# A change to a kernel

A Trainium2 kernel in Tile for eight cores. Each change is traced through the code before it is run; then its result is given, and at the end why.

## The inputs

From the reference program:

~~~python
kernel_name = 'mk_conv_seq_d2_conv_nchw256_cc1be4'
~~~

The reference program's inputs, by name, type and shape, before any split over the cores:

~~~text
x: bfloat16 [32, 256, 32, 32]
L0_conv_Wg: bfloat16 [128, 256]
L0_conv_bg: bfloat16 [128]
L0_conv_Wth: bfloat16 [128, 256]
L0_conv_bth: bfloat16 [128]
L0_conv_Wph: bfloat16 [128, 256]
L0_conv_bph: bfloat16 [128]
L0_conv_Ww: bfloat16 [256, 128]
L0_conv_bw: bfloat16 [256]
L0_conv_gamma: bfloat16 [256]
L0_conv_beta: bfloat16 [256]
L1_conv_weights: bfloat16 [256, 256, 3, 3]
L1_conv_gamma: bfloat16 [256]
L1_conv_beta: bfloat16 [256]
~~~

## The kernel

This version passes the check below.

~~~python
import math
import ml_dtypes
import numpy as np
from concourse import mybir
from concourse.libnrt import (
    PhysicalAddress,
    get_dma_mask_from_physical,
    logical_to_physical_core_id,
)
BF16 = mybir.dt.bfloat16
F16 = mybir.dt.float16
F32 = mybir.dt.float32
AF = mybir.ActivationFunctionType
ALU = mybir.AluOpType
ET = mybir.EngineType
AX = mybir.AxisListType
GROUPS = [list(range(8))]
J = 4
HW = 1024
PW = 34
EPS = 1e-5
G = 4
DIRECT = 2
NPIX = 32 * HW
O_X = 0
O_U = 16384
O_YP = 28672
O_ZZ = 36864
O_REC = 53248
O_P = 36864
O_TH = 69632
O_PH = 73728
O_G = 77824
O_YN = 84064
O_SGN = 90112
O_HS = 99328
O_UP = 108544
O_RAW = 117760
O_A = 127232
O_WY = 136576
O_V = 153664
O_YC = 153664
O_ZERO = 157760
def input_shard_spec():
    return {"x": (("core_a", "core_b", "hbm"), None, None, None)}
def kernel(tc, ins, outs):
    nc = tc.nc
    out = outs[0]
    x_in = ins["x"]
    eye = np.eye(128, dtype=np.float32)
    identb_d = nc.inline_tensor(eye.astype(ml_dtypes.bfloat16), name="c_identb")
    with (
        tc.sbuf_pool(name="misc", bufs=1) as misc,
        tc.sbuf_pool(name="main", bufs=1) as main,
    ):
        xt = [main.tile([128, 2, HW], BF16, name=f"x{j}", offset=O_X + j * 4096) for j in range(J)]
        wsm = misc.tile([128, 3, 256], BF16, name="wsm")
        ww = misc.tile([128, 2, 128], BF16, name="ww")
        identb = misc.tile([128, 128], BF16, name="identb")
        identh = misc.tile([128, 128], F16, name="identh")
        vecb = misc.tile([128, 16], BF16, name="vecb")
        vec = misc.tile([128, 16], F32, name="vec")
        raw = [main.tile([128, 2304], BF16, name=f"raw{h}", offset=O_RAW + h * 4608) for h in range(2)]
        def xview(j):
            return x_in[j].rearrange("(k p) h w -> p k (h w)", p=128)
        nc.scalar.dma_start(out=identb[:], in_=identb_d[:, :])
        for i, n in enumerate(("L0_conv_Wth", "L0_conv_Wph", "L0_conv_Wg")):
            nc.scalar.dma_start(out=wsm[:, i, :], in_=ins[n][:, :])
        for k in range(2):
            nc.sync.dma_start(out=xt[0][:, k, :], in_=xview(0)[:, k, :])
        with nc.allow_non_contiguous_dma("small vectors"):
            for c, n in ((0, "L0_conv_bth"), (1, "L0_conv_bph"), (2, "L0_conv_bg")):
                nc.gpsimd.dma_start(out=vecb[:, c : c + 1], in_=ins[n].rearrange("(p o) -> p o", o=1))
        nc.scalar.dma_start(out=ww[:], in_=ins["L0_conv_Ww"].rearrange("(k p) c -> p k c", p=128))
        nc.sync.dma_start(out=xt[1][:], in_=xview(1))
        wv = ins["L1_conv_weights"].rearrange("(k p) i a b -> k p (i a b)", p=128)
        for h in range(2):
            nc.sync.dma_start(out=raw[h][:], in_=wv[h])
        nc.sync.dma_start(out=xt[2][:], in_=xview(2))
        nc.sync.dma_start(out=xt[3][:], in_=xview(3))
        with nc.allow_non_contiguous_dma("small vectors"):
            for c, n in ((4, "L0_conv_gamma"), (6, "L0_conv_beta")):
                nc.sync.dma_start(out=vecb[:, c : c + 2], in_=ins[n].rearrange("(k p) -> p k", p=128))
            for c, n in ((8, "L1_conv_gamma"), (12, "L1_conv_beta")):
                for half in range(2):
                    nc.sync.dma_start(
                        out=vecb[half * 64 : half * 64 + 64, c : c + 4], in_=ins[n].rearrange("(g p) -> p g", p=64)
                    )
        nc.vector.tensor_copy(vec[:, 0:3], vecb[:, 0:3])
        nc.vector.tensor_copy(identh[:], identb[:])
        mhalf = misc.tile([128, 2], F32, name="mhalf")
        nc.gpsimd.memset(mhalf[:], -0.5)
        st1 = misc.tile([128, 2, 8, 6], F32, name="st1")
        mv1 = misc.tile([128, 2, 2], F32, name="mv1")
        rcv1 = misc.tile([128, 8, 4], F32, name="rcv1")
        gl1 = misc.tile([128, 2, 2], F32, name="gl1")
        s1 = misc.tile([128, 2], F32, name="s1")
        t1 = misc.tile([128, 2], F32, name="t1")
        tmp1 = misc.tile([128, 2], F32, name="tmp1")
        nm1 = misc.tile([128, 2], F32, name="nm1")
        asum = misc.tile([128, 2], F32, name="asum")
        asg = misc.tile([128, 4], F32, name="asg")
        en = misc.tile([128, 4], F32, name="en")
        acc = misc.tile([128, G, 12], F32, name="acc")
        nc.gpsimd.memset(acc[:], 0.0)
        rsall = misc.tile([128, J, 8, 1], F32, name="rsall")
        inr = misc.tile([128, 2], F32, name="inr")
        inrb = misc.tile([128, 2], BF16, name="inrb")
        ones = misc.tile([128, 1], BF16, name="ones")
        flag = misc.tile([1, 1], mybir.dt.int32, name="flag")
        nc.gpsimd.memset(ones[:], 1.0)
        W1 = misc.tile([128, 2, 3, 64], BF16, name="W1")
        wT = misc.tile([128, 6, 128], BF16, name="wT")
        wwT = misc.tile([128, 2, 128], BF16, name="wwT")
        wy = [main.tile([128, 2, HW], F16, name=f"wy{j}", offset=O_WY + j * 4096) for j in range(J)]
        U = main.tile([128, 2, 12, 256], BF16, name="U", offset=O_U)
        sgn = [main.tile([128, 9, 256], BF16, name=f"sgn{h}", offset=O_SGN + h * 4608) for h in range(2)]
        hs = [main.tile([128, 9, 256], BF16, name=f"hs{h}", offset=O_HS + h * 4608) for h in range(2)]
        up = [main.tile([128, 2, 3, 256], BF16, name=f"up{h}", offset=O_UP + h * 3072) for h in range(2)]
        e02 = main.tile([128, 2, 3, 256], BF16, name="e02", offset=O_UP + 6144)
        def sign_weights(h, part):
            isl = slice(part * 128, part * 128 + 128)
            nc.scalar.activation(
                sgn[h][:, :, isl].rearrange("p t i -> p i t"),
                raw[h][:].rearrange("p (i t) -> p i t", t=9)[:, isl], AF.Sign,
            )
        def abs_weights(h):
            nc.vector.tensor_reduce(asum[:, h : h + 1], raw[h][:], AX.X, ALU.add, apply_absolute_value=True)
        def prep_weights(h):
            nc.gpsimd.tensor_scalar_mul(hs[h][:], sgn[h][:], 0.5)
            nc.gpsimd.tensor_tensor(e02[:, h], hs[h][:, 0:3], hs[h][:, 6:9], ALU.add)
            nc.gpsimd.tensor_tensor(up[h][:, 0], e02[:, h], hs[h][:, 3:6], ALU.add)
            nc.gpsimd.tensor_tensor(up[h][:, 1], e02[:, h], hs[h][:, 3:6], ALU.subtract)
        def utrans(ps_tile, h, k, grp, eng):
            pt = ps_tile(BF16, 1024)
            for e in range(6):
                kk, kx = grp * 2 + e // 3, e % 3
                isl = slice(k * 128, (k + 1) * 128)
                if kk == 0:
                    src = sgn[h][:, kx, isl]
                elif kk == 3:
                    src = sgn[h][:, 6 + kx, isl]
                else:
                    src = up[h][:, kk - 1, kx, isl]
                nc.tensor.transpose(pt[:, e * 128 : (e + 1) * 128], src, identb[:])
            dst = U[:, k, grp * 6 : grp * 6 + 6, h * 128 : (h + 1) * 128]
            srcp = pt[:, :768].rearrange("p (e o) -> p e o", o=128)
            if eng == "v":
                nc.vector.tensor_copy(dst, srcp)
            else:
                nc.scalar.copy(dst, srcp)
        def w1trans(ps_tile):
            pt = ps_tile(BF16, 1024)
            for k in range(2):
                for kx in range(3):
                    e = k * 3 + kx
                    nc.tensor.transpose(
                        pt[:, e * 64 : e * 64 + 64], sgn[0][0:64, 3 + kx, k * 128 : (k + 1) * 128], identb[0:64, 0:64]
                    )
            nc.vector.tensor_copy(W1[:].rearrange("p a b c -> p (a b c)"), pt[:, :384])
        with tc.psum_pool(name="psA", bufs=1) as psA:
            def mm(dtype=F32, n=512):
                return psA.tile([128, n], dtype, name="mm", tag="mm", bufs=4)
            zero = main.tile([128, 512], BF16, name="zero", offset=O_ZERO)
            nc.vector.memset(zero[:], 0.0)
            def warm(n):
                ps = mm()
                for _ in range(n):
                    nc.tensor.matmul(ps[:], zero[:, :128], zero[:], start=True, stop=True)
            th, ph, gT, P, yn = {}, {}, {}, {}, {}
            def wtrans():
                pw = mm(BF16, 1024)
                for i in range(3):
                    for k in range(2):
                        q = i * 2 + k
                        nc.tensor.transpose(
                            pw[:, q * 128 : (q + 1) * 128], wsm[:, i, k * 128 : (k + 1) * 128], identb[:]
                        )
                nc.vector.tensor_copy(wT[:].rearrange("p a b -> p (a b)"), pw[:, :768])
            def wwtrans():
                pw = mm(BF16, 1024)
                for k in range(2):
                    nc.tensor.transpose(pw[:, k * 128 : (k + 1) * 128], ww[:, k, :], identb[:])
                nc.vector.tensor_copy(wwT[:].rearrange("p a b -> p (a b)"), pw[:, :256])
            def project(j, wi, n):
                d = ph if wi else th
                if n == 0:
                    o = (O_PH if wi else O_TH) + j % 2 * 2048
                    d[j] = main.tile([128, HW], F16, name=f"{'ph' if wi else 'th'}{j}", offset=o)
                ps = mm()
                for k in range(2):
                    nc.tensor.matmul(
                        ps[:], wT[:, wi * 2 + k, :], xt[j][:, k, n * 512 : (n + 1) * 512],
                        start=(k == 0), stop=(k == 1),
                    )
                dsl = d[j][:, n * 512 : (n + 1) * 512]
                if wi == 0:
                    nc.scalar.activation(dsl, ps[:], AF.Identity, bias=vec[:, 0:1])
                else:
                    nc.vector.tensor_scalar_add(dsl, ps[:], vec[:, 1:2])
            def project_g(j, q):
                if q == 0:
                    gT[j] = main.tile([128, 8, 129], F16, name=f"g{j}", offset=O_G + j % 3 * 2080)
                    nc.gpsimd.memset(gT[j][:, :, 128:129], 1.0)
                ps = mm()
                for t in range(4):
                    m = q * 4 + t
                    for k in range(2):
                        nc.tensor.matmul(
                            ps[:, t * 128 : (t + 1) * 128], xt[j][:, k, m * 128 : (m + 1) * 128], wT[:, 4 + k, :],
                            start=(k == 0), stop=(k == 1),
                        )
                nc.vector.tensor_copy(
                    gT[j][:, q * 4 : q * 4 + 4, :128], ps[:].rearrange("p (t c) -> p t c", c=128)
                )
            def qkv(j):
                return [
                    lambda: project(j, 1, 0), lambda: project(j, 0, 0), lambda: project(j, 0, 1),
                    lambda: project(j, 1, 1), lambda: project_g(j, 0), lambda: project_g(j, 1),
                ]
            def ftile(j, m):
                if m == 0:
                    P[j] = main.tile([128, 8, HW], F16, name=f"P{j}", offset=O_P + (j % 2) * 16384)
                ps = psA.tile([128, HW], F32, name="f", tag="f", bufs=2)
                for n in range(2):
                    nc.tensor.matmul(
                        ps[:, n * 512 : (n + 1) * 512], ph[j][:, m * 128 : (m + 1) * 128],
                        th[j][:, n * 512 : (n + 1) * 512], start=True, stop=True,
                    )
                nc.scalar.activation(P[j][:, m, :], ps[:], AF.Exp)
            ypsum = {}
            def ytile(j, t):
                if t == 0:
                    yn[j] = main.tile([128, 8, 128], F16, name=f"yn{j}", offset=O_YN + (j % 2) * 2048)
                if t % 2 == 0:
                    ypsum[j] = mm()
                ps = ypsum[j]
                o = (t % 2) * 129
                for m in range(8):
                    nc.tensor.matmul(
                        ps[:, o : o + 129], P[j][:, m, t * 128 : (t + 1) * 128], gT[j][:, m, :],
                        start=(m == 0), stop=(m == 7),
                    )
                if t % 2 == 1:
                    v = ps[:, :258].rearrange("p (t c) -> p t c", c=129)
                    rs = rsall[:, j, t - 1 : t + 1, :]
                    nc.vector.reciprocal(rs, v[:, :, 128:129])
                    nc.vector.tensor_tensor(
                        yn[j][:, t - 1 : t + 1, :], v[:, :, :128], rs.broadcast_to([128, 2, 128]), ALU.mult
                    )
            yc = {}
            def ytrans(j, n):
                pt = mm(F16, 1024)
                for t in range(4):
                    nc.tensor.transpose(pt[:, t * 128 : (t + 1) * 128], yn[j][:, n * 4 + t, :], identh[:])
                yc[j, n] = main.tile([128, 512], F16, name=f"yc{j}{n}", offset=O_YC + (j * 2 + n) % 4 * 1024)
                nc.vector.tensor_scalar_add(yc[j, n][:], pt[:, :512], vec[:, 2:3])
            def wyout(j, n):
                for h in range(2):
                    ps = mm()
                    nc.tensor.matmul(ps[:], wwT[:, h, :], yc[j, n][:], start=True, stop=True)
                    nc.vector.bn_stats(st1[:, h, j * 2 + n, :], ps[:])
                    nc.scalar.copy(wy[j][:, h, n * 512 : (n + 1) * 512], ps[:])
            def in_range():
                r = rsall[:].rearrange("p a b c -> p (a b c)")
                junk = misc.tile([128, J * 8], BF16, name="junk")
                nc.vector.tensor_scalar(
                    junk[:], r, 1.0 / 60000.0, 0.0, ALU.is_ge, ALU.add, accum_out=inr[:, 0:1])
                nc.vector.tensor_scalar(
                    junk[:], r, 1.0 / 64.0, 0.0, ALU.is_le, ALU.add, accum_out=inr[:, 1:2])
                nc.vector.tensor_copy(inrb[:], inr[:])
            def set_flag():
                ps = mm()
                for c in range(2):
                    nc.tensor.matmul(ps[0:1, 0:1], inrb[:, c : c + 1], ones[:], start=(c == 0), stop=(c == 1))
                nc.vector.tensor_scalar(flag[:], ps[0:1, 0:1], float(2 * 128 * J * 8), None, ALU.not_equal)
            def local_stats():
                for h in range(2):
                    nc.vector.bn_aggr(mv1[:, h, :], st1[:, h, :, :].rearrange("p a b -> p (a b)"))
                nc.vector.tensor_tensor(tmp1[:], mv1[:, :, 0], mv1[:, :, 0], ALU.mult)
                nc.vector.tensor_tensor(mv1[:, :, 1], tmp1[:], mv1[:, :, 1], ALU.add)
            def unsafe():
                return nc.values_load(flag[:], min_val=0, max_val=1) != 0
            def safe_attention(j):
                o = 158784
                thf = main.tile([128, HW], F32, name=f"thf{j}", offset=o)
                phf = main.tile([128, HW], F32, name=f"phf{j}", offset=o + 4096)
                Ps = main.tile([128, HW], F16, name=f"Ps{j}", offset=o + 8192)
                PT = main.tile([128, 8, 128], F16, name=f"PT{j}", offset=o + 10240)
                gs = main.tile([128, 8, 128], F16, name=f"gs{j}", offset=o + 12288)
                ys = main.tile([128, 8, 128], F16, name=f"ys{j}", offset=o + 14336)
                ycs = main.tile([128, 512], F16, name=f"ycs{j}", offset=o + 16384)
                mx = misc.tile([128, 3], F32, name="mx", tag="mx", bufs=1)
                for wi, d in ((0, thf), (1, phf)):
                    for n in range(2):
                        nsl = slice(n * 512, (n + 1) * 512)
                        ps = mm()
                        for k in range(2):
                            nc.tensor.matmul(
                                ps[:], wT[:, wi * 2 + k, :], xt[j][:, k, nsl], start=(k == 0), stop=(k == 1)
                            )
                        nc.vector.tensor_scalar_add(d[:, nsl], ps[:], vec[:, wi : wi + 1])
                for q in range(2):
                    ps = mm()
                    for t in range(4):
                        m = q * 4 + t
                        for k in range(2):
                            nc.tensor.matmul(
                                ps[:, t * 128 : (t + 1) * 128], xt[j][:, k, m * 128 : (m + 1) * 128],
                                wT[:, 4 + k, :], start=(k == 0), stop=(k == 1),
                            )
                    nc.vector.tensor_copy(gs[:, q * 4 : q * 4 + 4, :], ps[:].rearrange("p (t c) -> p t c", c=128))
                for t in range(8):
                    ps = psA.tile([128, HW], F32, name="f", tag="f", bufs=2)
                    for n in range(2):
                        nsl = slice(n * 512, (n + 1) * 512)
                        nc.tensor.matmul(
                            ps[:, nsl], thf[:, t * 128 : (t + 1) * 128], phf[:, nsl], start=True, stop=True
                        )
                    nc.vector.tensor_reduce(mx[:, 0:1], ps[:], AX.X, ALU.max)
                    nc.vector.tensor_scalar_mul(mx[:, 0:1], mx[:, 0:1], -1.0)
                    nc.scalar.activation(Ps[:], ps[:], AF.Exp, bias=mx[:, 0:1], accum_out=mx[:, 1:2])
                    pt = mm(F16, 1024)
                    for m in range(8):
                        nc.tensor.transpose(
                            pt[:, m * 128 : (m + 1) * 128], Ps[:, m * 128 : (m + 1) * 128], identh[:]
                        )
                    nc.vector.tensor_copy(PT[:].rearrange("p a b -> p (a b)"), pt[:])
                    py = mm()
                    for m in range(8):
                        nc.tensor.matmul(py[:, :128], PT[:, m, :], gs[:, m, :], start=(m == 0), stop=(m == 7))
                    nc.vector.reciprocal(mx[:, 2:3], mx[:, 1:2])
                    nc.vector.tensor_scalar_mul(ys[:, t, :], py[:, :128], mx[:, 2:3])
                for n in range(2):
                    pt = mm(F16, 1024)
                    for t in range(4):
                        nc.tensor.transpose(pt[:, t * 128 : (t + 1) * 128], ys[:, n * 4 + t, :], identh[:])
                    nc.vector.tensor_scalar_add(ycs[:], pt[:, :512], vec[:, 2:3])
                    for h in range(2):
                        ps = mm()
                        nc.tensor.matmul(ps[:], wwT[:, h, :], ycs[:], start=True, stop=True)
                        nc.vector.bn_stats(st1[:, h, j * 2 + n, :], ps[:])
                        nc.scalar.copy(wy[j][:, h, n * 512 : (n + 1) * 512], ps[:])
            with tc.manual_schedule(engines={ET.PE, ET.Activation, ET.DVE}):
                warm(8)
                wtrans()
                warm(4)
                for piece in qkv(0)[:4]:
                    piece()
                fill = qkv(0)[4:] + [wwtrans] + qkv(1) + [lambda: abs_weights(0), lambda: abs_weights(1)]
                for m in range(8):
                    ftile(0, m)
                    for piece in fill[:2] if m < 4 else fill[:1]:
                        piece()
                    fill = fill[2 if m < 4 else 1 :]
                assert not fill
                for j in range(J):
                    fill = {t: [] for t in range(9)}
                    if j > 0:
                        fill[0].append(lambda: ytrans(j - 1, 1))
                        fill[1].append(lambda: wyout(j - 1, 1))
                    fill[4].append(lambda: ytrans(j, 0))
                    fill[5].append(lambda: wyout(j, 0))
                    if j + 2 < J:
                        for t, piece in enumerate(qkv(j + 2)):
                            fill[t + 2].append(piece)
                    if j < 2:
                        fill[2].append(lambda: sign_weights(j, 0))
                        fill[6].append(lambda: sign_weights(j, 1))
                        fill[7].append(lambda: prep_weights(j))
                    if j == 2:
                        for q in range(4):
                            fill[q + 4].append(lambda q=q: utrans(mm, 0, q // 2, q % 2, "v"))
                        fill[6].append(lambda: w1trans(mm))
                    for t in range(8):
                        if j + 1 < J - 1:
                            ftile(j + 1, t)
                        elif j + 1 < J and t < 4:
                            ftile(j + 1, 2 * t)
                            ftile(j + 1, 2 * t + 1)
                        ytile(j, t)
                        for piece in fill[t]:
                            piece()
                ytrans(J - 1, 1)
                in_range()
                utrans(mm, 1, 0, 0, "s")
                wyout(J - 1, 1)
                set_flag()
                local_stats()
                for q in range(1, 4):
                    utrans(mm, 1, q // 2, q % 2, "s")
                warm(12)
                with tc.If(unsafe(), preferred_fallthrough_block=False):
                    for j in range(J):
                        safe_attention(j)
                    local_stats()
            nc.vector.tensor_copy(vec[:, 4:16], vecb[:, 4:16])
            nc.vector.tensor_scalar_mul(vec[:, 4:6], vec[:, 4:6], math.sqrt(8.0))
            nc.vector.tensor_scalar_mul(vec[:, 8:12], vec[:, 8:12], math.sqrt(NPIX))
            with tc.collective(replica_groups=GROUPS, shared_outs=[rcv1[:]], sems=48) as cc:
                inc = cc.remote_dma_broadcast_einops(
                    rcv1[:], mv1[:].rearrange("p a b -> p (a b)"), remote_sem=cc.sems[0], repeat="R p f -> S p R f"
                )
                cc.wait_inc(cc.sems[0], inc, acquire=[rcv1[:]])
            with nc.allow_non_contiguous_dma("small vectors"):
                for half in range(2):
                    for q in range(2):
                        nc.sync.dma_start(
                            out=asg[half * 64 : half * 64 + 64, q::2], in_=asum[q * 64 : q * 64 + 64, :]
                        )
            nc.gpsimd.tensor_scalar_mul(asg[:], asg[:], 1.0 / (2304.0 * math.sqrt(EPS * NPIX)))
            nc.gpsimd.tensor_tensor(asg[:], asg[:], asg[:], ALU.mult)
            nc.vector.tensor_reduce(
                gl1[:].rearrange("p a b -> p (a b)"), rcv1[:].rearrange("p r f -> p f r"), AX.X, ALU.add
            )
            nc.vector.tensor_scalar_mul(nm1[:], gl1[:, :, 0], -0.125)
            nc.vector.tensor_tensor(tmp1[:], nm1[:], gl1[:, :, 0], ALU.mult)
            nc.vector.tensor_tensor(tmp1[:], tmp1[:], gl1[:, :, 1], ALU.add)
            nc.vector.tensor_scalar(tmp1[:], tmp1[:], 0.0, 8.0 * EPS, ALU.max, ALU.add)
            nc.gpsimd.tensor_tensor(tmp1[:], tmp1[:], mhalf[:], ALU.pow)
            nc.vector.tensor_tensor(s1[:], tmp1[:], vec[:, 4:6], ALU.mult)
            nc.vector.tensor_tensor(t1[:], nm1[:], s1[:], ALU.mult)
            nc.vector.tensor_tensor(t1[:], t1[:], vec[:, 6:8], ALU.add)
        V = {}
        at = {}
        for j in range(J):
            for k in range(2):
                o = (O_A if j < 2 else O_RAW) + (j % 2 * 2 + k) * 2336
                at[j, k] = main.tile([128, PW * PW], BF16, name=f"a{j}{k}", offset=o)
                nc.gpsimd.memset(at[j, k][:], 0.0)
        rec = main.tile([128, 12, 7, 512], BF16, name="rec", offset=O_REC)
        zz = main.tile([128, G, J, 512], BF16, name="zz", offset=O_ZZ)
        with tc.psum_pool(name="psB", bufs=1) as psB:
            def bank():
                return psB.tile([128, 512], F32, name="M", tag="M", bufs=8)
            def aview(j, k):
                return at[j, k][:].rearrange("p (h w) -> p h w", w=PW)
            def residual(j, k):
                vt = misc.tile([128, HW], F16, name="vt", tag="vt", bufs=2)
                nc.vector.tensor_scalar(vt[:], wy[j][:, k, :], s1[:, k : k + 1], t1[:, k : k + 1], ALU.mult, ALU.add)
                z = xt[j][:, k, :]
                nc.vector.tensor_tensor(z, vt[:], z, ALU.add)
                nc.scalar.activation(aview(j, k)[:, 1:33, 1:33], z.rearrange("p (h w) -> p h w", w=32), AF.Sign)
                for half in range(2):
                    for q in range(2):
                        nc.sync.dma_start(
                            out=zz[half * 64 : half * 64 + 64, k * 2 + q, j, :],
                            in_=xt[j][q * 64 : q * 64 + 64, k, half * 512 : half * 512 + 512],
                        )
            def wino_in(j, k):
                if k == 0:
                    V[j] = main.tile([128, 2, 4, 16, PW], BF16, name=f"V{j}", offset=O_V + j * 8704)
                a = aview(j, k)
                d = [a[:, i : i + 31 : 2, :] for i in range(4)]
                nc.vector.tensor_tensor(V[j][:, k, 1], d[1], d[2], ALU.add)
                nc.vector.tensor_tensor(V[j][:, k, 2], d[2], d[1], ALU.subtract)
                nc.vector.tensor_tensor(V[j][:, k, 0], d[0], d[2], ALU.subtract)
                nc.gpsimd.tensor_tensor(V[j][:, k, 3], d[1], d[3], ALU.subtract)
            def ypt(g, j):
                return main.tile([128, 512], F16, name=f"yp{g}{j}", offset=O_YP + (g % 2) * 4096 + j * 1024)
            yp = {}
            def conv_direct(g, j):
                assert g == 0
                ps = bank()
                i = 0
                for k in range(2):
                    a = aview(j, k)
                    for ky in range(3):
                        for kx in range(3):
                            w = W1[:, k, kx, :] if ky == 1 else U[:, k, (9 if ky else 0) + kx, 0:64]
                            for half in range(2):
                                nc.tensor.matmul(
                                    ps[half * 64 : half * 64 + 64, :], w,
                                    a[:, half * 16 + ky : half * 16 + ky + 16, kx : kx + 32],
                                    start=(i == 0), stop=(i == 17), tile_position=(0, 64 * half),
                                )
                            i += 1
                y = yp[g, j] = ypt(g, j)
                nc.scalar.activation(y[:], ps[:], AF.Copy, accum_out=acc[:, g, 2 * j : 2 * j + 1])
                sq = misc.tile([128, 512], F16, name="sq", tag="sq", bufs=1)
                nc.scalar.activation(sq[:], ps[:], AF.Square, accum_out=acc[:, g, 8 + j : 9 + j])
            M, c1 = {}, {}
            def conv_pe(g, j):
                for pair in ((1, 2), (0, 3)):
                    ps = bank()
                    for o, kk in enumerate(pair):
                        M[g, j, kk] = ps[:, o * 256 : o * 256 + 256]
                        i = 0
                        for k in range(2):
                            for kx in range(3):
                                for half in range(2):
                                    nc.tensor.matmul(
                                        ps[half * 64 : half * 64 + 64, o * 256 : o * 256 + 256],
                                        U[:, k, kk * 3 + kx, g * 64 : g * 64 + 64],
                                        V[j][:, k, kk, half * 8 : half * 8 + 8, kx : kx + 32],
                                        start=(i == 0), stop=(i == 5), tile_position=(0, 64 * half),
                                    )
                                i += 1
                    if pair == (1, 2):
                        c1[g, j] = misc.tile([128, 512], F16, name="c1", tag="c1", bufs=3)
                        nc.scalar.copy(c1[g, j][:], ps[:])
            def conv_out(g, j):
                c = c1[g, j]
                ca = misc.tile([128, 512], F16, name="ca", tag="ca", bufs=1)
                y = yp[g, j] = ypt(g, j)
                yv = y[:].rearrange("p (t r w) -> p t r w", r=2, w=32)
                def r8(ap):
                    return ap.rearrange("p (t w) -> p t w", w=32)
                nc.vector.tensor_tensor(ca[:, :256], c[:, :256], c[:, 256:], ALU.add)
                nc.vector.tensor_tensor(ca[:, 256:], c[:, :256], c[:, 256:], ALU.subtract)
                nc.vector.scalar_tensor_tensor(
                    yv[:, :, 0, :], r8(ca[:, :256]), 0.0, r8(M[g, j, 0]), ALU.add, ALU.add,
                    accum_out=acc[:, g, 2 * j : 2 * j + 1],
                )
                nc.vector.scalar_tensor_tensor(
                    yv[:, :, 1, :], r8(ca[:, 256:]), 0.0, r8(M[g, j, 3]), ALU.add, ALU.subtract,
                    accum_out=acc[:, g, 2 * j + 1 : 2 * j + 2],
                )
                sq = misc.tile([128, 512], F16, name="sq", tag="sq", bufs=1)
                nc.scalar.activation(sq[:], y[:], AF.Square, accum_out=acc[:, g, 8 + j : 9 + j])
            phase = tc.manual_schedule(engines={ET.PE, ET.Activation, ET.DVE})
            phase.__enter__()
            for j in range(3):
                residual(j, 0)
                residual(j, 1)
            conv_direct(0, 0)
            nc.vector.reciprocal(en[:], asg[:])
            residual(3, 0)
            residual(3, 1)
            conv_direct(0, 1)
            for j in (2, 3, 0, 1):
                wino_in(j, 0)
                wino_in(j, 1)
            conv_pe(0, 2)
            conv_pe(0, 3)
            conv_out(0, 2)
            conv_out(0, 3)
            for g in range(G):
                rcv2 = misc.tile([128, 2, 8, 12], F32, name=f"rcv2{g}")
                gl2 = misc.tile([128, 2], F32, name=f"gl2{g}")
                tm2 = misc.tile([128, 2], F32, name=f"tm2{g}")
                s2 = misc.tile([128, 1], F32, name=f"s2{g}")
                t2 = misc.tile([128, 1], F32, name=f"t2{g}")
                slots = [(g * 4 + j) % 12 for j in range(J)]
                with tc.collective(
                    replica_groups=GROUPS, shared_outs=[rcv2[:]], sems=1, stream="stats"
                ) as cc:
                    inc = 0
                    for dst in range(2):
                        for src in range(2):
                            inc += cc.remote_dma_broadcast_einops(
                                rcv2[dst * 64 : dst * 64 + 64, src], acc[src * 64 : src * 64 + 64, g, :],
                                remote_sem=cc.sems[0], repeat="R p f -> S p R f",
                            )
                    cc.wait_inc(cc.sems[0], inc, acquire=[rcv2[:]])
                if g + 1 < G:
                    conv_pe(g + 1, 0)
                if 0 < g < G - 1:
                    conv_pe(g + 1, 1)
                    conv_out(g + 1, 0)
                nc.vector.tensor_reduce(
                    gl2[:, 0:1], rcv2[:, :, :, 0:8].rearrange("p a r f -> p (a r) f"), AX.XY, ALU.add
                )
                nc.vector.tensor_reduce(
                    gl2[:, 1:2], rcv2[:, :, :, 8:12].rearrange("p a r f -> p (a r) f"), AX.XY, ALU.add
                )
                nc.vector.tensor_scalar_mul(tm2[:, 0:1], gl2[:, 0:1], -1.0 / NPIX)
                nc.vector.scalar_tensor_tensor(
                    tm2[:, 1:2], tm2[:, 0:1], gl2[:, 0:1], gl2[:, 1:2], ALU.mult, ALU.add
                )
                nc.vector.tensor_scalar(tm2[:, 1:2], tm2[:, 1:2], 0.0, en[:, g : g + 1], ALU.max, ALU.add)
                nc.gpsimd.tensor_tensor(tm2[:, 1:2], tm2[:, 1:2], mhalf[:, 0:1], ALU.pow)
                nc.vector.tensor_tensor(s2[:], tm2[:, 1:2], vec[:, 8 + g : 9 + g], ALU.mult)
                nc.vector.scalar_tensor_tensor(
                    t2[:], tm2[:, 0:1], s2[:], vec[:, 12 + g : 13 + g], ALU.mult, ALU.add
                )
                with tc.collective(
                    replica_groups=GROUPS, shared_outs=[tm2[:]] + [rec[:, s] for s in slots], sems=2 * J + 2, stream="ship", alternate_barrier_sems=True
                ) as cc:
                    for j in range(J):
                        vb = misc.tile([128, 512], BF16, name="vb", tag="vb", bufs=2)
                        if j == 0:
                            nc.vector.tensor_scalar(vb[:], yp[g, j][:], s2[:], t2[:], ALU.mult, ALU.add)
                        else:
                            nc.scalar.activation(vb[:], yp[g, j][:], AF.Identity, bias=t2[:], scale=s2[:])
                        o = zz[:, g, j, :]
                        nc.vector.tensor_tensor(o, vb[:], o, ALU.add)
                    ship(tc, cc, out, zz, rec, slots, g)
                if g + 1 < G:
                    for j in range(g > 0, J):
                        if j + 1 < J:
                            conv_pe(g + 1, j + 1)
                        conv_out(g + 1, j)
            phase.__exit__(None, None, None)
def ship(tc, cc, out, zz, rec, slots, g):
    nc = tc.nc
    csl = slice(g * 64, (g + 1) * 64)
    for arm in tc.SwitchCoreId([ET.Pool, ET.SP], n=128):
        r = arm.logical % 8
        base = arm.logical - r
        phys = [logical_to_physical_core_id(base + q, arm.node_id_4) for q in range(8)]
        masks = [None] + [get_dma_mask_from_physical(phys[q], phys[0]) for q in range(1, 8)]
        bits = [0] + [m.bit_count() for m in masks[1:]]
        near = [q for q in range(1, 8) if bits[q] == 16]
        far = [q for q in range(1, 8) if bits[q] != 16]
        if r == 0:
            cc.wait_entry_barrier(synchronizes=[])
            ov = out.rearrange("(r j) c a b -> j c r (a b)", j=J)
            for jsl in (slice(0, 1), slice(1, 4)) if g == 0 else (slice(0, 4),):
                for half in range(2):
                    nc.sync.dma_start(
                        out=ov[jsl, csl, 0, half * 512 : half * 512 + 512].rearrange("j c n -> c j n"),
                        in_=zz[half * 64 : half * 64 + 64, g, jsl],
                    )
            for j in range(J):
                for q, ranks in enumerate((near, far)):
                    assert ranks == list(range(ranks[0], ranks[-1] + 1))
                    rsl = slice(ranks[0] - 1, ranks[-1])
                    dst = rec[:, slots[j], rsl]
                    cc.wait_inc(cc.sems[2 * j + q], sum(bits[a] for a in ranks), acquire=[dst])
                    for half in range(2):
                        nc.sync.dma_start(
                            out=ov[j, csl, ranks[0] : ranks[-1] + 1, half * 512 : half * 512 + 512],
                            in_=rec[half * 64 : half * 64 + 64, slots[j], rsl],
                        )
        else:
            pa = PhysicalAddress.from_phys(phys[0], node_id=arm.node_id_4)
            for j in range(J):
                cc.remote_dma(
                    rec[:, slots[j], r - 1, :], zz[:, g, j, :],
                    remote_sem=cc.sems[2 * j + (r in far)], pid=pa.pnc, routing_id=pa.rid,
                    dma_engine_mask=masks[r], local_sem=cc.sems[2 * J + (r in far)],
                )
            cc.wait_inc(
                cc.sems[2 * J + (r in far)], J * bits[r], acquire_for_writing=[zz[:, g]],
                block_collective=(g == G - 1),
            )
~~~

## The check

Each version is built for the chip and then run in the instruction-level simulator with its race detector on. The run must end, and the outputs must be finite and agree with the reference within bounds. A version can fail by a data race, a semaphore race, a deadlock, NaN or inf, wrong values, a read of memory that it has not written, or a refusal by the build. The simulator fills memory that was never written with NaN and refuses most reads of bytes that still belong to an earlier tile. Tile gives a tile its slot at its first write; tiles of one tag take their slots in the order in which the code first writes them, while other ready work may be reordered; a deadlock over slots is found when the kernel is built. The race detector takes semaphore waits and drains, with what follows from them, as order. Queue order serves between TensorE's matmuls and transposes, except in the row-tile case below; on another engine it does not order a compute instruction's write after an earlier compute instruction's read, whatever the distance. It also counts as data races, when nothing orders them, two engines on one PSUM bank and 32-partition quadrant, reads included; two matmuls from different row tiles of one tiling mode into one bank and quadrant; and two Pool instructions in which different Q7 cores both read or both write the same 16 partitions, the cores being counted from each operand's start partition. A wait on an engine's compute instruction covers its earlier compute instructions. Most reads of SBUF or PSUM bytes last written under another tensor's name are refused, padding included.

## Change 1, to the kernel above

~~~diff
--- before.py
+++ after.py
@@ -281,7 +281,7 @@
                 nc.vector.tensor_tensor(mv1[:, :, 1], tmp1[:], mv1[:, :, 1], ALU.add)
             def unsafe():
                 return nc.values_load(flag[:], min_val=0, max_val=1) != 0
-            def safe_attention(j):
+            def safe_attention(j, scratch, scores):
                 o = 158784
                 thf = main.tile([128, HW], F32, name=f"thf{j}", offset=o)
                 phf = main.tile([128, HW], F32, name=f"phf{j}", offset=o + 4096)
@@ -290,57 +290,53 @@
                 gs = main.tile([128, 8, 128], F16, name=f"gs{j}", offset=o + 12288)
                 ys = main.tile([128, 8, 128], F16, name=f"ys{j}", offset=o + 14336)
                 ycs = main.tile([128, 512], F16, name=f"ycs{j}", offset=o + 16384)
+                p0, p1 = scratch[0][:], scratch[1][:]
+                p0h = p0.bitcast(F16)
+                ps2 = scores[:]
                 mx = misc.tile([128, 3], F32, name="mx", tag="mx", bufs=1)
                 for wi, d in ((0, thf), (1, phf)):
                     for n in range(2):
                         nsl = slice(n * 512, (n + 1) * 512)
-                        ps = mm()
                         for k in range(2):
                             nc.tensor.matmul(
-                                ps[:], wT[:, wi * 2 + k, :], xt[j][:, k, nsl], start=(k == 0), stop=(k == 1)
+                                p0, wT[:, wi * 2 + k, :], xt[j][:, k, nsl], start=(k == 0), stop=(k == 1)
                             )
-                        nc.vector.tensor_scalar_add(d[:, nsl], ps[:], vec[:, wi : wi + 1])
+                        nc.vector.tensor_scalar_add(d[:, nsl], p0, vec[:, wi : wi + 1])
                 for q in range(2):
-                    ps = mm()
                     for t in range(4):
                         m = q * 4 + t
                         for k in range(2):
                             nc.tensor.matmul(
-                                ps[:, t * 128 : (t + 1) * 128], xt[j][:, k, m * 128 : (m + 1) * 128],
+                                p1[:, t * 128 : (t + 1) * 128], xt[j][:, k, m * 128 : (m + 1) * 128],
                                 wT[:, 4 + k, :], start=(k == 0), stop=(k == 1),
                             )
-                    nc.vector.tensor_copy(gs[:, q * 4 : q * 4 + 4, :], ps[:].rearrange("p (t c) -> p t c", c=128))
+                    nc.vector.tensor_copy(gs[:, q * 4 : q * 4 + 4, :], p1.rearrange("p (t c) -> p t c", c=128))
                 for t in range(8):
-                    ps = psA.tile([128, HW], F32, name="f", tag="f", bufs=2)
                     for n in range(2):
                         nsl = slice(n * 512, (n + 1) * 512)
                         nc.tensor.matmul(
-                            ps[:, nsl], thf[:, t * 128 : (t + 1) * 128], phf[:, nsl], start=True, stop=True
+                            ps2[:, nsl], thf[:, t * 128 : (t + 1) * 128], phf[:, nsl], start=True, stop=True
                         )
-                    nc.vector.tensor_reduce(mx[:, 0:1], ps[:], AX.X, ALU.max)
+                    nc.vector.tensor_reduce(mx[:, 0:1], ps2, AX.X, ALU.max)
                     nc.vector.tensor_scalar_mul(mx[:, 0:1], mx[:, 0:1], -1.0)
-                    nc.scalar.activation(Ps[:], ps[:], AF.Exp, bias=mx[:, 0:1], accum_out=mx[:, 1:2])
-                    pt = mm(F16, 1024)
+                    nc.scalar.activation(Ps[:], ps2, AF.Exp, bias=mx[:, 0:1], accum_out=mx[:, 1:2])
                     for m in range(8):
                         nc.tensor.transpose(
-                            pt[:, m * 128 : (m + 1) * 128], Ps[:, m * 128 : (m + 1) * 128], identh[:]
+                            p0h[:, m * 128 : (m + 1) * 128], Ps[:, m * 128 : (m + 1) * 128], identh[:]
                         )
-                    nc.vector.tensor_copy(PT[:].rearrange("p a b -> p (a b)"), pt[:])
-                    py = mm()
+                    nc.vector.tensor_copy(PT[:].rearrange("p a b -> p (a b)"), p0h)
                     for m in range(8):
-                        nc.tensor.matmul(py[:, :128], PT[:, m, :], gs[:, m, :], start=(m == 0), stop=(m == 7))
+                        nc.tensor.matmul(p1[:, :128], PT[:, m, :], gs[:, m, :], start=(m == 0), stop=(m == 7))
                     nc.vector.reciprocal(mx[:, 2:3], mx[:, 1:2])
-                    nc.vector.tensor_scalar_mul(ys[:, t, :], py[:, :128], mx[:, 2:3])
+                    nc.vector.tensor_scalar_mul(ys[:, t, :], p1[:, :128], mx[:, 2:3])
                 for n in range(2):
-                    pt = mm(F16, 1024)
                     for t in range(4):
-                        nc.tensor.transpose(pt[:, t * 128 : (t + 1) * 128], ys[:, n * 4 + t, :], identh[:])
-                    nc.vector.tensor_scalar_add(ycs[:], pt[:, :512], vec[:, 2:3])
+                        nc.tensor.transpose(p0h[:, t * 128 : (t + 1) * 128], ys[:, n * 4 + t, :], identh[:])
+                    nc.vector.tensor_scalar_add(ycs[:], p0h[:, :512], vec[:, 2:3])
                     for h in range(2):
-                        ps = mm()
-                        nc.tensor.matmul(ps[:], wwT[:, h, :], ycs[:], start=True, stop=True)
-                        nc.vector.bn_stats(st1[:, h, j * 2 + n, :], ps[:])
-                        nc.scalar.copy(wy[j][:, h, n * 512 : (n + 1) * 512], ps[:])
+                        nc.tensor.matmul(p1, wwT[:, h, :], ycs[:], start=True, stop=True)
+                        nc.vector.bn_stats(st1[:, h, j * 2 + n, :], p1)
+                        nc.scalar.copy(wy[j][:, h, n * 512 : (n + 1) * 512], p1)
             with tc.manual_schedule(engines={ET.PE, ET.Activation, ET.DVE}):
                 warm(8)
                 wtrans()
@@ -387,13 +383,21 @@
                 wyout(J - 1, 1)
                 set_flag()
                 local_stats()
+                scratch = [mm(), mm()]
+                scores = psA.tile([128, HW], F32, name="f", tag="f", bufs=2)
+                idle = mm()
+                def wide(dtype, n):
+                    return psA.tile([128, 2 * n], dtype, name="f", tag="f", bufs=2)
                 for q in range(1, 4):
-                    utrans(mm, 1, q // 2, q % 2, "s")
-                warm(12)
+                    utrans(wide, 1, q // 2, q % 2, "s")
+                nc.tensor.matmul(idle[:], zero[:, :128], zero[:], start=True, stop=True)
                 with tc.If(unsafe(), preferred_fallthrough_block=False):
                     for j in range(J):
-                        safe_attention(j)
+                        safe_attention(j, scratch, scores)
                     local_stats()
+                nc.vector.tensor_copy(wwT[0:1, 0, 0:1], wy[J - 1][0:1, 1, HW - 1 : HW])
+                for _ in range(11):
+                    nc.tensor.matmul(idle[:], zero[:, :128], zero[:], start=True, stop=True)
             nc.vector.tensor_copy(vec[:, 4:16], vecb[:, 4:16])
             nc.vector.tensor_scalar_mul(vec[:, 4:6], vec[:, 4:6], math.sqrt(8.0))
             nc.vector.tensor_scalar_mul(vec[:, 8:12], vec[:, 8:12], math.sqrt(NPIX))
~~~

### Trace

1. Hunks in diff order.
 a. `safe_attention(j, scratch, scores)`: new parameters.
 b. Its body: `p0`, `p1`, `p0h = p0.bitcast(F16)` and `ps2` replace the per-use `mm()` and `psA.tile(... tag="f")` tiles.
 c. Before the `If`: `scratch = [mm(), mm()]`, `scores` (tag "f"), `idle = mm()` and a helper `wide`. The three last `utrans` calls move from tag "mm" to tag "f". `warm(12)` becomes one matmul into `idle`.
 d. After the `If`: a [1,1] DVE copy from `wy[3]` into `wwT`, and eleven more matmuls into `idle`.

2. Shapes under tag "f". `wide(BF16, 1024)` makes [128, 2048] BF16, which is 4096 bytes per partition; `scores` is [128, 1024] F32, also 4096. Two slots of two banks and four "mm" slots of one bank make 8 banks, as before. In `utrans` the last transpose (e=5) writes columns 640 to 767, bytes 1280 to 1535, inside the first bank. `pt[:, :768]` reads exactly what was written; columns 768 to 2047 are never read. Sizes close.

3. Could the three `wide` tiles or `scores` starve for an "f" slot? The last earlier users are the `ftile(3, m)` calls, in the t=0..3 trips of j=2, each read by an Exp activation well before. q=1 takes one slot, q=2 the other, and q=3 waits for the `nc.scalar.copy` of q=1, which precedes it on ACT. `scores` is called earlier than these in the text, but takes its slot at its first write, `ps2[:, nsl]`, inside the `If`. By then q=2's tile needs only its ACT copy, issued before the branch. No slot waits on later work.

4. Could tag "mm" jam? Before the branch, `wyout(3,1)` uses two tiles, read by `bn_stats` and `nc.scalar.copy`; `set_flag` uses one, read by the `flag` tensor_scalar. All those readers stand earlier in the engines' manual order. `idle` is written before the branch and again after it, so it holds one slot across the block. Inside, `p0` and `p1` need two. Total 3 of 4, and no inner `mm()` remains in `safe_attention`. `scratch` is first written after `idle`, though called first; since the slot follows the write, this order is consistent.

5. Does creating `scratch` and `scores` outside while writing them only inside the `If` leave a read of unwritten bytes on the untaken path? Their accesses all sit in the block: every `p0`, `p1`, `ps2` read follows a matmul or transpose in the same trip. Nothing after the block names them. `idle` is never read, so no unwritten value can leave it.

6. Reuse of `p0` within `safe_attention(0)`. wi=0, n=0: two matmuls with start at k=0, then DVE reads `p0`. n=1 overwrites the same tile; Tile tracks the write after read on one tensor and inserts the wait. After wi=1, n=1, the transposes of t=0 write `p0h`, [128, 1024] F16 over the same 2048 bytes, and `PT` is copied from all 1024 columns. Is the bitcast a second name? It is a view of one tensor, so both dependency tracking and byte ownership stay with it. Transpose output dtype F16 matches `Ps`. Trip t=7 is alike; the n loop then writes 512 columns and reads `p0h[:, :512]`.

7. Reuse of `p1`. The projection writes four 128-column groups, each started and finished before the next, so clearing the bank's written-bits harms no open sum (the Trainium skill's PSUM page: the data stay, only bits clear). In t, `p1[:, :128]` accumulates over m with start at m=0 and is read by DVE. In the n, h loop the DVE `bn_stats` and the ACT copy both read `p1`: is that a bank collision? They are two engines on one bank within one tensor, which Tile serializes. The next h's matmul waits for both. `ps2` is read by DVE and then by Exp, which depends on `mx`; the next t's matmul waits for Exp. Across j the same reasoning holds; order costs overlap, not correctness.

8. The added copy: `wwT[0:1, 0, 0:1]` is [1,1] BF16 in SBUF and `wy[3][0:1, 1, 1023:1024]` is [1,1] F16 in SBUF, both starting at partition 0 and legal on DVE. The source was written by `wyout(3,1)` on ACT, or rewritten in the branch; Tile gives the wait. The destination overwrites a weight: who reads `wwT` later? `wyout` and `safe_attention` are its only readers, all earlier in the code, so the damage is unread, and the write waits for those PE reads.

9. The eleven late matmuls read `zero` at 157760 to 158783. Which later tensor covers it? `V[0]` runs from 153664 to 162367. Its first write, in `wino_in(0,0)`, must now wait for these matmuls through `zero`'s release. They stand earlier on PE and wait on nothing of V, so no cycle. The safe tensors start at 158784, just beyond `zero`, so the taken branch does not destroy it. psB banks over `idle` are first written by later PE matmuls, all spanning rows from 0, so queue order holds.

10. Weighing: no step yields a fault. Semaphores of the collectives and the values computed are untouched. The riskiest new access is the first write of outer-made `scratch` and `scores` inside the conditional, closed by slot assignment at first write and by free slots (step 4). What remains is the builder's treatment of tiles scoped that way, which the lines do not show failing. The forecast is a pass.

Verdict before the run: it passes the check (chance of passing: 77 in 100).

### Result

The version passed the check.

## Why change 1 passed

A near version deadlocked:

~~~text
concourse.bass_interp.DeadlockException: Deadlock detected!
Tile mm_1047 (needed by I-1038, BassTileConditionalBlock from kernel.py::394) is waiting for a slot of tag 'mm' (without tag= or offset=, a tile's tag is its name) of pool 'psA' (bufs=4); only 1 of that tag's slots is held (by mm_1022), but this control-flow block can't start until as many are free as its body uses.
If the tiles on a line above must be live at the same time, raise bufs= for their tag or give some of them another tag.
Core 0, ins I-2195, InstTensorCopy from kernel.py::398 deadlocked waiting for instruction I-1306, InstMatmult from kernel.py::341 to complete in instruction I-2195
[cut]
~~~

From that version to this one:

~~~diff
--- before.py
+++ after.py
@@ -282,5 +282,5 @@
             def unsafe():
                 return nc.values_load(flag[:], min_val=0, max_val=1) != 0
-            def safe_attention(j):
+            def safe_attention(j, scratch, scores):
                 o = 158784
                 thf = main.tile([128, HW], F32, name=f"thf{j}", offset=o)
@@ -291,55 +291,51 @@
                 ys = main.tile([128, 8, 128], F16, name=f"ys{j}", offset=o + 14336)
                 ycs = main.tile([128, 512], F16, name=f"ycs{j}", offset=o + 16384)
+                p0, p1 = scratch[0][:], scratch[1][:]
+                p0h = p0.bitcast(F16)
+                ps2 = scores[:]
                 mx = misc.tile([128, 3], F32, name="mx", tag="mx", bufs=1)
                 for wi, d in ((0, thf), (1, phf)):
                     for n in range(2):
                         nsl = slice(n * 512, (n + 1) * 512)
-                        ps = mm()
                         for k in range(2):
                             nc.tensor.matmul(
-                                ps[:], wT[:, wi * 2 + k, :], xt[j][:, k, nsl], start=(k == 0), stop=(k == 1)
+                                p0, wT[:, wi * 2 + k, :], xt[j][:, k, nsl], start=(k == 0), stop=(k == 1)
                             )
-                        nc.vector.tensor_scalar_add(d[:, nsl], ps[:], vec[:, wi : wi + 1])
+                        nc.vector.tensor_scalar_add(d[:, nsl], p0, vec[:, wi : wi + 1])
                 for q in range(2):
-                    ps = mm()
                     for t in range(4):
                         m = q * 4 + t
                         for k in range(2):
                             nc.tensor.matmul(
-                                ps[:, t * 128 : (t + 1) * 128], xt[j][:, k, m * 128 : (m + 1) * 128],
+                                p1[:, t * 128 : (t + 1) * 128], xt[j][:, k, m * 128 : (m + 1) * 128],
                                 wT[:, 4 + k, :], start=(k == 0), stop=(k == 1),
                             )
-                    nc.vector.tensor_copy(gs[:, q * 4 : q * 4 + 4, :], ps[:].rearrange("p (t c) -> p t c", c=128))
+                    nc.vector.tensor_copy(gs[:, q * 4 : q * 4 + 4, :], p1.rearrange("p (t c) -> p t c", c=128))
                 for t in range(8):
-                    ps = psA.tile([128, HW], F32, name="f", tag="f", bufs=2)
                     for n in range(2):
                         nsl = slice(n * 512, (n + 1) * 512)
                         nc.tensor.matmul(
-                            ps[:, nsl], thf[:, t * 128 : (t + 1) * 128], phf[:, nsl], start=True, stop=True
+                            ps2[:, nsl], thf[:, t * 128 : (t + 1) * 128], phf[:, nsl], start=True, stop=True
                         )
-                    nc.vector.tensor_reduce(mx[:, 0:1], ps[:], AX.X, ALU.max)
+                    nc.vector.tensor_reduce(mx[:, 0:1], ps2, AX.X, ALU.max)
                     nc.vector.tensor_scalar_mul(mx[:, 0:1], mx[:, 0:1], -1.0)
-                    nc.scalar.activation(Ps[:], ps[:], AF.Exp, bias=mx[:, 0:1], accum_out=mx[:, 1:2])
-                    pt = mm(F16, 1024)
+                    nc.scalar.activation(Ps[:], ps2, AF.Exp, bias=mx[:, 0:1], accum_out=mx[:, 1:2])
                     for m in range(8):
                         nc.tensor.transpose(
-                            pt[:, m * 128 : (m + 1) * 128], Ps[:, m * 128 : (m + 1) * 128], identh[:]
+                            p0h[:, m * 128 : (m + 1) * 128], Ps[:, m * 128 : (m + 1) * 128], identh[:]
                         )
-                    nc.vector.tensor_copy(PT[:].rearrange("p a b -> p (a b)"), pt[:])
-                    py = mm()
+                    nc.vector.tensor_copy(PT[:].rearrange("p a b -> p (a b)"), p0h)
                     for m in range(8):
-                        nc.tensor.matmul(py[:, :128], PT[:, m, :], gs[:, m, :], start=(m == 0), stop=(m == 7))
+                        nc.tensor.matmul(p1[:, :128], PT[:, m, :], gs[:, m, :], start=(m == 0), stop=(m == 7))
                     nc.vector.reciprocal(mx[:, 2:3], mx[:, 1:2])
-                    nc.vector.tensor_scalar_mul(ys[:, t, :], py[:, :128], mx[:, 2:3])
+                    nc.vector.tensor_scalar_mul(ys[:, t, :], p1[:, :128], mx[:, 2:3])
                 for n in range(2):
-                    pt = mm(F16, 1024)
                     for t in range(4):
-                        nc.tensor.transpose(pt[:, t * 128 : (t + 1) * 128], ys[:, n * 4 + t, :], identh[:])
-                    nc.vector.tensor_scalar_add(ycs[:], pt[:, :512], vec[:, 2:3])
+                        nc.tensor.transpose(p0h[:, t * 128 : (t + 1) * 128], ys[:, n * 4 + t, :], identh[:])
+                    nc.vector.tensor_scalar_add(ycs[:], p0h[:, :512], vec[:, 2:3])
                     for h in range(2):
-                        ps = mm()
-                        nc.tensor.matmul(ps[:], wwT[:, h, :], ycs[:], start=True, stop=True)
-                        nc.vector.bn_stats(st1[:, h, j * 2 + n, :], ps[:])
-                        nc.scalar.copy(wy[j][:, h, n * 512 : (n + 1) * 512], ps[:])
+                        nc.tensor.matmul(p1, wwT[:, h, :], ycs[:], start=True, stop=True)
+                        nc.vector.bn_stats(st1[:, h, j * 2 + n, :], p1)
+                        nc.scalar.copy(wy[j][:, h, n * 512 : (n + 1) * 512], p1)
             with tc.manual_schedule(engines={ET.PE, ET.Activation, ET.DVE}):
                 warm(8)
@@ -388,11 +384,15 @@
                 set_flag()
                 local_stats()
+                scratch = [mm(), mm()]
+                scores = psA.tile([128, HW], F32, name="f", tag="f", bufs=2)
+                idle = mm()
+                def wide(dtype, n):
+                    return psA.tile([128, 2 * n], dtype, name="f", tag="f", bufs=2)
                 for q in range(1, 4):
-                    utrans(mm, 1, q // 2, q % 2, "s")
-                idle = mm()
+                    utrans(wide, 1, q // 2, q % 2, "s")
                 nc.tensor.matmul(idle[:], zero[:, :128], zero[:], start=True, stop=True)
                 with tc.If(unsafe(), preferred_fallthrough_block=False):
                     for j in range(J):
-                        safe_attention(j)
+                        safe_attention(j, scratch, scores)
                     local_stats()
                 nc.vector.tensor_copy(wwT[0:1, 0, 0:1], wy[J - 1][0:1, 1, HW - 1 : HW])
~~~

The place where this could most easily break is the conditional block's demand for PSUM slots. The message states the rule: the block "can't start until as many are free as its body uses". In the near version `idle` is written before the `If` and again after it, so it holds one of the four "mm" slots across the block, while `safe_attention(j)` still allocates its own tiles by `mm()`. The block then waits with "only 1 of that tag's slots is held"; that holder is `idle`, the only "mm" tile used on both sides of the block, since its later matmuls come after it. The DVE copy into `wwT`, which the message names, waits in turn for a matmul inside the block, the one in `safe_attention` that reads `wwT`.

Here the body calls no `mm()`. Its PSUM accesses go through `scratch` (two tiles, `p0` and `p1`) and `scores` (one "f" tile). With `idle` the "mm" demand is three of four, so `scratch = [mm(), mm()]` and the parameter passing keep the build free of the cycle. The `wide` calls put the last three `utrans` tiles on "f", where their `nc.scalar.copy` readers precede the branch and release them.

Reuse of `p0`, `p1` and `ps2` is ordered by Tile's tracking within one tensor, `bn_stats` against the ACT copy of `p1` included.

On a chip. No chip run of this version is shown, and a pass in the simulator leaves that open.

The trace in hindsight. The forecast was right. Step 4 decided it: `idle` held across the block, two tiles for `p0` and `p1`, no inner `mm()`, three of four slots. It did not state the message's rule that the block can't start until as many slots are free as its body uses, but its count satisfies it.

Step 9 holds in "later PE matmuls, all spanning rows from 0, so queue order holds": `conv_direct` uses `tile_position=(0, 64 * half)`, so only the column tiles differ and the row start stays 0.

Steps 3 and 4 assumed that first writes inside the block take slots like any others. The pass settles that doubt for the build, and also step 10's doubt about tiles made outside the block. Whether the unsafe branch's values are right was not run, as far as the result shows.

To carry over. When a PSUM tile that the body does not use is kept live across a Tile conditional, and the body's tiles of its tag are first written inside the block, count the slots of its tag that the body uses plus those held across it against `bufs`, since the block then can't start until as many are free as its body uses.
